# A change to a kernel

A Trainium2 kernel in raw Bass. Each change is traced through the code before it is run; then its result is given, and at the end why.

## The inputs

The reference program's inputs, by name, type and shape:

~~~text
x: float32 [16, 1024, 512]
ctx_768: float32 [16, 64, 384]
L0_xattn_Wq: float32 [512, 512]
L0_xattn_Wk: float32 [384, 512]
L0_xattn_Wv: float32 [384, 512]
L0_xattn_Wo: float32 [512, 512]
L0_xattn_bo: float32 [512]
L0_ffn_gate_w: bfloat16 [32, 512]
L0_ffn_bias: float32 [32]
L0_ffn_W1: bfloat16 [32, 512, 256]
L0_ffn_W3: bfloat16 [32, 512, 256]
L0_ffn_W2: bfloat16 [32, 256, 512]
L0_ffn_sw1: bfloat16 [256, 512]
L0_ffn_sw3: bfloat16 [256, 512]
L0_ffn_sw2: bfloat16 [512, 256]
~~~

## The kernel

This version passes the check below. Parts that the changes do not touch are left out, as marked.

~~~python
import math
from contextlib import ExitStack
import concourse.bass as bass
from concourse import mybir
F32 = mybir.dt.float32
F32R = mybir.dt.float32r
F16 = mybir.dt.float16
BF16 = mybir.dt.bfloat16
I32 = mybir.dt.int32
U32 = mybir.dt.uint32
ALU = mybir.AluOpType
ACT = mybir.ActivationFunctionType
AX = mybir.AxisListType
P = 128
# ... lines 15 to 19 left out
E, TOP, CAP, I = 32, 4, 512, 256
TOKENS = B * S
TILES = TOKENS // P
GROUPS = TILES // 4
TPB = S // P
SLOTS = E * CAP
KI = I // P
ROW = D + E
PAD = CAP
LINE = 16
EPS = 1e-5
SKIP = float(1 << 20)
TOPSLOT = float(1 << 22)
ABSENT, TAKEN = -3.0e38, 3.0e38
LN2 = math.log(2.0)
GUESS_SCALE, GUESS_BIAS = -0.5 * LN2 / 2.0 ** 23, 0.5 * LN2 * (127.0 - 0.0435)
CENTRE = 1.0 + 1.7e-4
EXPONENT = 0x7F800000
P_SCALE, M_TOP = 2.0 ** 12, 2.0 ** 14
XRING = 5
PAIRB = B // 2
X_LOAD, LN1_SUM, LN1_SQUARE, ROOTS, XT_LOAD, XT_SPLIT, SCORES, MIX, X1 = 2, 3, 4, 6, 6, 7, 8, 9, 10
X2, LOGITS, FFN_UP, FFN_DOWN = 13, 14, 17, 19
# ... lines 43 to 48 stand in the diff
    return t if 0 <= t < TILES else None
def group_at(n, lag):
    g = (n - lag) // 4
    return g if (n - lag) % 4 == 0 and 0 <= g < GROUPS else None
def pair_at(n, lag):
    q = (n - lag) // 2
    return q if (n - lag) % 2 == 0 and 0 <= q < TILES // 2 else None
def roots_at(n):
    k = (n - ROOTS) // 2
    return k if (n - ROOTS) % 2 == 0 and 0 <= k < TILES // 2 + LATER else None
def chunk_at(n, lag):
    b, j = divmod(n - lag, TPB)
    return (b, j) if 0 <= b < B else (None, None)
def kv_job(n):
    for bp in range(PAIRB):
        for q in range(2):
            if n == max(16 * bp - 1, 0) + 4 * q:
                return bp, q
# ... lines 67 to 74 left out
def after(eng, sem, count):
    if count > 0:
        eng.wait_ge(sem, count)
def build(nc, x, xT, ctxT, wqT, wk, wv, wo, bo, gateT, bias, w1, w3, w2, sw1T, sw3T, sw2T, out):
    x2aug = nc.dram_tensor("x2aug", (TOKENS + PAD, ROW), F32, kind="Internal").ap()
    table = nc.dram_tensor("slot_table", (SLOTS, LINE), I32, kind="Internal").ap()
    tokens_and_experts(nc, x, xT, ctxT, wqT, wk, wv, wo, bo, gateT, bias, w1, w3, w2, sw1T, sw3T, sw2T, out, x2aug, table)
def tokens_and_experts(nc, x, xT, ctxT, wqT, wk, wv, wo, bo, gateT, bias, w1, w3, w2, sw1T, sw3T, sw2T, out, x2aug, table):
    stack = ExitStack()
    with stack:
        ident = stack.enter_context(nc.sbuf_tensor("ident", [P, P], F32))
        memory = ExitStack()
        def sb(name, shape, dt):
            return memory.enter_context(nc.sbuf_tensor(name, shape, dt))
        def pb(name):
            return memory.enter_context(nc.psum_tensor(name, [P, 512], F32))
        def sem(name):
            return stack.enter_context(nc.semaphore(name))
# ... lines 93 to 115 left out
        xr = sb("xr", [P, 4 * XRING, D], F32)
# ... lines 117 to 142 left out
        bound = sb("bound", [P, 1], F32)
        power = sb("power", [P, 2], F32)
        m_scale = sb("m_scale", [P, 2], F32)
        o_scale = sb("o_scale", [P, 2], F32)
        lexp = sb("lexp", [P, 4, E], F32)
        score = sb("score", [P, 4, E], F32)
        biased = sb("biased", [P, 4, E + TOP], F32)
        best = sb("best", [P, 4, 8], F32)
        taken = sb("taken", [P, 4, E + TOP], F32)
        member = sb("member", [P, 4, E], BF16)
        before = sb("before", [P, E], BF16)
        gsum = sb("gsum", [P, E], F32)
        wm = sb("wm", [P, 4, E], F32)
        wsum = sb("wsum", [P, 4], F32)
        wr = sb("wr", [P, 4], F32)
        over = sb("over", [P, 4, E], F32)
        x2t_h = sb("x2t_h", [P, 2, KD, 4 * P], F16)
        x2t_l = sb("x2t_l", [P, 2, KD, 4 * P], F16)
# ... lines 161 to 166 stand in the diff
        slot_f = sb("slot_f", [P, 4, 8], F32)
        wfull = sb("wfull", [P, 2, 4, E], F32)
        place = taken[:, :, 0:E]
        S_ps, O_ps, BOUND_ps = [pb("S_ps0"), pb("S_ps1")], pb("O_ps"), pb("BOUND_ps")
        PREP_ps, R_ps, G_ps, U_ps = pb("PREP_ps"), pb("R_ps"), pb("G_ps"), pb("U_ps")
        logit_ps = R_ps[:, 0:4 * E].rearrange("p (i e) -> p i e", i=4)
        rank_ps = R_ps[:, 4 * E:8 * E].rearrange("p (i e) -> p i e", i=4)
        kv_ps = PREP_ps[:, :].rearrange("p (q b j) -> p q b j", q=PAIRS, b=2)
        wk_loaded, wv_loaded, wo_loaded, wq_loaded = sem("wk_loaded"), sem("wv_loaded"), sem("wo_loaded"), sem("wq_loaded")
        bo_loaded, ffn_loaded, down_loaded, fill_stored = sem("bo_loaded"), sem("ffn_loaded"), sem("down_loaded"), sem("fill_stored")
        zero_set, fill_set, const_set, ident_set = sem("zero_set"), sem("fill_set"), sem("const_set"), sem("ident_set")
        head_set, mean_set, wq_ready, bo_hi_set, bo_ready = sem("head_set"), sem("mean_set"), sem("wq_ready"), sem("bo_hi_set"), sem("bo_ready")
        down_ready = sem("token_down_ready")
        zrow = xr[:, 8:10, :].rearrange("p a d -> p (a d)")[:, 0:ROW]
        fill = xr[:, 16:20, :].rearrange("p a d -> p (a d)")[:, 0:SLOTS // P * LINE].bitcast(I32)
        down_raw = xr[:, 11, :].bitcast(BF16).rearrange("p (c d) -> p c d", c=KI)
        bo_raw = xr[0:33, 12, :]
        mean_q = xr[:, 13, 0:PAIRS]
        x_loaded = [[sem(f"x_loaded{g}_{k}") for k in range(2)] for g in range(XRING)]
        xt_loaded = [sem(f"xt_loaded{r}") for r in range(2)]
        ctx_loaded = sem("ctx_loaded")
        out_stored = [[sem(f"out_stored{g}_{k}") for k in range(2)] for g in range(XRING)]
# ... lines 189 to 194 stand in the diff
        max_done, below_done, sum_done, rsum_done = sem("max_done"), sem("below_done"), sem("sum_done"), sem("rsum_done")
        exp_done, p_hi, x2_done, x2_hi = sem("exp_done"), sem("p_hi"), sem("x2_done"), sem("x2_hi")
        prob_done = sem("prob_done")
        p_lo, x1_done, x2_lo = sem("p_lo"), sem("x1_done"), sem("x2_lo")
        sum1_done, shift1_done, var1, shift2_done, var2 = sem("sum1_done"), sem("shift1_done"), sem("var1"), sem("shift2_done"), sem("var2")
        wasted = sem("wasted")
        mv_set, root, guessed = sem("mv_set"), sem("root"), sem("guessed")
        maxima, v_max_done, bound_set, bound_done, scale_step = (sem("maxima"), sem("v_max_done"), sem("bound_set"),
                                                                 sem("bound_done"), sem("scale_step"))
        scaled = sem("scaled")
        kv_done, kv_read = sem("kv_done"), sem("kv_read")
        prep_done, prep_hi, prep_lo = sem("prep_done"), sem("prep_hi"), sem("prep_lo")
        g_done, u_done = sem("g_done"), sem("u_done")
        g_free, u_free = sem("g_free"), sem("u_free")
        th_done, ht_hi, ht_lo = sem("th_done"), sem("ht_hi"), sem("ht_lo")
        lexp_done, lexp_plus, score_done, biased_done = sem("lexp_done"), sem("lexp_plus"), sem("score_done"), sem("biased_done")
        best_done, cut_done, mark_done, member_done = sem("best_done"), sem("cut_done"), sem("mark_done"), sem("member_done")
        counted, rank_done, rank_read = sem("counted"), sem("rank_done"), sem("rank_read")
        weigh, w_ready = sem("weigh"), sem("w_ready")
        over_done, placed, spread, slots_ready = sem("over_done"), sem("placed"), sem("spread"), sem("slots_ready")
        passed = sem("passed")
# ... lines 216 to 224 left out
        def x_pair(g, k):
            r = 4 * (g % XRING) + 2 * k
            return xr[:, r:r + 2, :]
        def x_tile(t):
            return xr[:, t % (4 * XRING), :]
        memory.close()
        (load_weights, experts_sync, experts_gpsimd, experts_tensor, experts_scalar,
         experts_vector) = experts(nc, stack, ident, w1, w3, w2, out, x2aug, table)
        with nc.Block() as block:
            @block.sync
            def _(sp):
# ... lines 236 to 238 left out
                def load_tokens(g, k):
                    r = g % XRING
                    after(sp, out_stored[r][k], (g // XRING) * 16)
# ... lines 242 to 252 left out
                def set_up():
# ... lines 254 to 274 left out
                    sp.dma_start(table.rearrange("(e p c) l -> p e (c l)", e=E, p=P),
                                 fill.rearrange("p (e c) -> p e c", e=E)).then_inc(fill_stored, 16)
                def step(n):
# ... lines 278 to 285 left out
                    if t is not None:
                        sp.wait_ge(x2_done, t + 1)
                        sp.dma_start(x2_tiles[t][:, 0:D], x2[:, t % 2, :]).then_inc(x2_stored[t % 2], 16)
                        g, i = t // 4, t % 4
                        after(sp, u_done, g * 4 - 6)
# ... lines 291 to 294 left out
                    if t is not None:
                        after(sp, o_done, t - 1)
# ... lines 297 to 299 left out
                    for k in range(2):
                        g = group_at(n, OUT + k)
                        if g is not None:
                            sp.wait_ge(g_free, g * 4 + 3 + k)
                            sp.wait_ge(u_free, g * 4 + 3 + k)
                            sp.dma_start(out_pairs[2 * g + k], x_pair(g, k)).then_inc(out_stored[g % XRING][k], 16)
                    q = pair_at(n, X_LOAD)
                    if q is not None and q >= 4:
                        load_tokens(q // 2, q % 2)
                    g = group_at(n, W_STORE)
                    if g is not None:
                        sp.wait_ge(w_ready, g + 1)
                        sp.dma_start(w_groups[g][:, :, D:ROW], wfull[:, g % 2]).then_inc(w_stored[g % 2], 16)
                    for e in range(EARLY_SETS):
                        if n == TILES + 8 + 2 * e:
                            sp.wait_ge(prep_done, B * 8)
                            load_weights(sp, e)
                    for e in range(EARLY_SETS, WEIGHT_SETS):
                        if n == TILES + 14 + (e - EARLY_SETS) // 3:
                            sp.wait_ge(scores_done, TILES)
                            sp.wait_ge(o_done, TILES)
                            load_weights(sp, e)
                set_up()
                for n in range(STEPS):
# ... lines 324 to 332 stand in the diff
                    b = t // TPB
                    if t % TPB == 0:
                        pe.wait_ge(prep_hi, b * 8 + 4)
                        pe.wait_ge(prep_lo, b * 8 + 4)
                    pe.wait_ge(xt_hi, t + 1)
                    pe.wait_ge(xt_lo, t + 1)
                    after(pe, exp_done, t - 1)
                    m = 0
                    high, low = xt_h[:, t % 2, :, :], xt_l[:, t % 2, :, :]
                    for kc in range(KD):
                        for left, right in ((high, a_h), (high, a_l), (low, a_h)):
                            last = pe.matmul(S_ps[t % 2][:, :], left[:, kc, :], right[:, b % 2, kc, :],
                                             start=(m == 0), stop=(m == 3 * KD - 1))
                            m += 1
                    last.then_inc(scores_done, 1)
                def mix(t):
                    b = t // TPB
                    if t % TPB == 0:
# ... lines 351 to 360 left out
                    last.then_inc(o_done, 1)
# ... lines 362 to 385 left out
                def down_tile(bank, i):
                    m = 0
                    for c in range(KI):
                        for part in (ht_h, ht_l):
# ... lines 390 to 447 left out
                def step(n):
# ... lines 449 to 463 left out
                    for c in range(2):
                        g = group_at(n, FFN_UP + c)
                        if g is not None:
                            after(pe, g_free, g * 4 + c)
                            up_half(G_ps, 0, g, c).then_inc(g_done, 1)
                            after(pe, u_free, g * 4 + c)
                            up_half(U_ps, I, g, c).then_inc(u_done, 1)
                    for j in range(2):
                        g = group_at(n, FFN_DOWN + j)
                        if g is not None:
                            if g == 0 and j == 0:
                                pe.wait_ge(down_ready, 1)
                            pe.wait_ge(ht_hi, g * 2 + 2)
                            pe.wait_ge(ht_lo, g * 2 + 2)
                            pe.wait_ge(g_free, g * 4 + 2 + j)
                            down_tile(G_ps, 2 * j).then_inc(g_done, 1)
                            pe.wait_ge(u_free, g * 4 + 2 + j)
                            down_tile(U_ps, 2 * j + 1).then_inc(u_done, 1)
# ... lines 482 to 484 left out
                    g = group_at(n, MEMBERS)
# ... lines 486 to 489 left out
                pe.wait_ge(exp_done, TILES)
                pe.wait_ge(x1_done, TILES)
                pe.wait_ge(scale_step, PAIRB * 5)
                pe.wait_ge(prep_lo, B * 8)
                pe.wait_ge(rank_read, GROUPS)
                pe.wait_ge(g_free, GROUPS * 4)
                pe.wait_ge(u_free, GROUPS * 4)
                experts_tensor(pe)
            @block.scalar
            def _(act):
                def moments(n):
                    t = at(n, LN1_SUM)
                    if t is not None:
                        r = slice(t % 2, t % 2 + 1)
                        act.wait_ge(x_loaded[t // 4 % XRING][t % 4 // 2], (t // 4 // XRING) * 16 + 16)
# ... lines 505 to 535 left out
                def step(n):
# ... lines 537 to 550 left out
                    if b is not None:
# ... lines 552 to 555 left out
                        else:
                            after(act, o_done, b * TPB - TPB)
# ... lines 558 to 561 left out
                    if t is not None:
# ... lines 563 to 565 left out
                        after(act, x2_stored[t % 2], t // 2 * 16)
# ... lines 567 to 573 left out
                    if m is not None:
# ... lines 575 to 577 left out
                        act.activation(rs[:, m % 2].rearrange("p w i -> p (w i)"), nt[:, 0, :].bitcast(I32), ACT.Exp,
# ... lines 579 to 593 left out
                    g = group_at(n, ROUTE)
# ... lines 595 to 614 left out
                    if (n - FFN_UP) % 4 > 1 or not 0 <= n - FFN_UP < TILES:
                        moments(n)
                        moments2(n)
                    for c in range(2):
                        g = group_at(n, FFN_UP + c)
                        if g is not None:
                            act.wait_ge(g_done, g * 4 + c + 1)
                            after(act, ht_lo, g * 2 + c)
                            act.activation(hid[:, :], G_ps[:, :], ACT.Tanh, scale=0.5).then_inc(th_done, 1)
# ... lines 624 to 626 left out
                            after(act, u_done, g * 4)
                            act.activation(ht_h[:, c, :], hid[:, :], ACT.Copy).then_inc(ht_hi, 1)
                for n in range(STEPS):
                    step(n)
                act.wait_ge(kv_done, PAIRB * 2)
                act.wait_ge(o_done, TILES)
                act.wait_ge(xt_lo, TILES)
                for r in range(2):
                    act.wait_ge(x2_stored[r], TILES // 2 * 16)
                    act.wait_ge(w_stored[r], GROUPS // 2 * 16)
                for r in range(XRING):
                    for k in range(2):
                        act.wait_ge(out_stored[r][k], len(range(r, GROUPS, XRING)) * 16)
                act.wait_ge(ident_set, 2)
                experts_scalar(act)
            @block.gpsimd
            def _(pool):
                def file(t, first, end):
# ... lines 645 to 650 stand in the diff
                            pool.wait_ge(const_set, 11)
                        pool.wait_ge(slots_ready, 2 * g + 2)
                        pool.sem_inc(passed, 1)
                    for q in range(first, end):
                        pool.indirect_dma_start(
                            table, bass.IndirectOffsetOnAxis(ap=slot[:, g % 2, i, q:q + 1], axis=0),
                            tok_line[:, g % 2, i, :], None, bounds_check=SLOTS - 1, oob_is_err=False).then_inc(scattered[g % 2], 16)
                def step(n):
                    t = at(n, XT_SPLIT)
                    if t is not None:
                        pool.wait_ge(xt_hi, t + 1)
                        after(pool, scores_done, t - 1)
                        pool.tensor_tensor(xt_l[:, t % 2, :, :], xt[:, t % 2, :, :], xt_h[:, t % 2, :, :].bitcast(F32),
# ... lines 664 to 670 stand in the diff
                            pool.tensor_tensor(ht_l[:, c, :], hid[:, :], ht_h[:, c, :].bitcast(F32),
                                               ALU.subtract).then_inc(ht_lo, 1)
                    file(at(n, TABLE), 0, 2)
                    file(at(n, TABLE), 2, TOP)
                    t = at(n, SCORES)
                    if t is not None:
                        pool.wait_ge(rsum_done, t + 1)
                        pool.tensor_tensor(prob[:, t % 2, :, :], prob[:, t % 2, :, :],
                                           rsum[:, :].unsqueeze(2).to_broadcast([P, H, SKV]), ALU.mult).then_inc(prob_done, 1)
                pool.memset(zrow, 0.0).then_inc(zero_set, 1)
                pool.memset(kbd[:, :, :, :], 0.0).then_inc(zero_set, 1)
                pool.memset(vbd[:, :, :, :], 0.0).then_inc(zero_set, 1)
                pool.memset(ident[:, :], 0.0).then_inc(ident_set, 1)
                pool.wait_ge(ident_set, 1)
                pool.affine_select(out=ident[:, :], in_=ident[:, :], compare_op=ALU.not_equal, fill=1.0,
                                   base=0, pattern=[[-1, P]], channel_multiplier=1).then_inc(ident_set, 1)
                pool.iota(fill.rearrange("p (e c l) -> p e c l", e=E, l=LINE), [[0, E], [1, CAP // P], [0, LINE]], base=TOKENS,
                          channel_multiplier=CAP // P).then_inc(fill_set, 1)
                pool.memset(earlier[:, :], 0.0).then_inc(const_set, 1)
                pool.wait_ge(const_set, 1)
                pool.affine_select(out=earlier[:, :], in_=earlier[:, :], compare_op=ALU.is_ge, fill=1.0,
                                   base=0, pattern=[[-1, P]], channel_multiplier=1).then_inc(const_set, 1)
                pool.memset(ones[:, :], 1.0).then_inc(const_set, 1)
                pool.memset(first_slot[:, :], -TOPSLOT).then_inc(const_set, 1)
                pool.wait_ge(const_set, 4)
                pool.iota(first_slot[0:1, :], [[CAP, E]], base=0, channel_multiplier=0,
                          allow_small_or_imprecise_dtypes=True).then_inc(const_set, 1)
                pool.memset(before[:, :], 0.0).then_inc(const_set, 1)
                pool.memset(guess_bias[:, :], GUESS_BIAS).then_inc(const_set, 1)
                pool.memset(ones_f[:, :], 1.0).then_inc(const_set, 1)
                pool.memset(bo_max[:, :], 0.0).then_inc(const_set, 1)
                pool.iota(end_slot[:, :], [[CAP, E]], base=int(CAP - TOPSLOT), channel_multiplier=0,
                          allow_small_or_imprecise_dtypes=True).then_inc(const_set, 1)
# ... lines 704 to 719 stand in the diff
                    m = roots_at(n)
                    if m is None:
                        return
                    r, later = m % 2, m - LATER
                    half, whole = nt[:, 1, :], nt[:, 0, :]
                    y = rs[:, r].rearrange("p w i -> p (w i)")
                    if k == 0:
                        if m < TILES // 2:
                            dve.wait_ge(var1, 2 * m + 2)
                            after(dve, exp_done, 2 * m - 2)
                        if later >= 0:
                            dve.wait_ge(var2, 2 * later + 2)
                            after(dve, x2_done, 2 * later - 2)
                    if k < NEWTON:
                        after(dve, root, m * NEWTON + k)
                    if k == 0:
                        after(dve, guessed, m)
                        dve.tensor_scalar(whole, mv[:, r, :, :, 1].rearrange("p w i -> p (w i)"), EPS, None, ALU.add).then_inc(root, 1)
# ... lines 738 to 765 left out
                def scales(bp):
                    r, k = slice(bp % 2, bp % 2 + 1), bp * 5
                    tiles = bp * 2 * TPB
                    dve.wait_ge(bound_done, bp + 1)
                    after(dve, prep_hi, (bp - 1) * 16)
                    after(dve, prep_lo, (bp - 1) * 16)
                    after(dve, x1_done, tiles - 2 * TPB)
                    dve.tensor_scalar(power[:, 0:1], BOUND_ps[:, 0:1], 2.0 ** -90, None, ALU.max).then_inc(scale_step, 1)
                    dve.wait_ge(scale_step, k + 1)
                    dve.tensor_scalar(power[:, 0:1].bitcast(I32), power[:, 0:1].bitcast(I32), EXPONENT, None,
                                      ALU.bitwise_and).then_inc(scale_step, 1)
                    dve.wait_ge(scale_step, k + 2)
                    dve.reciprocal(power[:, 1:2], power[:, 0:1]).then_inc(scale_step, 1)
                    dve.wait_ge(scale_step, k + 3)
                    dve.tensor_scalar(m_scale[:, r], power[:, 1:2], M_TOP, None, ALU.mult).then_inc(scale_step, 1)
                    dve.tensor_scalar(o_scale[:, r], power[:, 0:1], 1.0 / (M_TOP * P_SCALE), None,
                                      ALU.mult).then_inc(scale_step, 1)
                def gate(g, c):
                    dve.wait_ge(th_done, g * 2 + c + 1)
                    dve.scalar_tensor_tensor(hid[:, :], hid[:, :], 1.0, G_ps[:, :], ALU.add, ALU.mult).then_inc(g_free, 1)
                def hidden(g, c):
# ... lines 787 to 792 stand in the diff
                    dve.scalar_tensor_tensor(o, bank[:, :], 0.5, o, ALU.mult, ALU.add).then_inc(free, 1)
                def route_sigmoid(g):
                    dve.wait_ge(lexp_plus, g + 1)
                    after(dve, weigh, g * 4)
                    dve.reciprocal(score[:, :, :], lexp[:, :, :]).then_inc(score_done, 1)
                def route_bias(g):
                    if g == 0:
                        dve.wait_ge(ffn_loaded, 4 * 16)
                    dve.wait_ge(score_done, g + 1)
                    after(dve, mark_done, g * 4)
                    dve.tensor_tensor(biased[:, :, 0:E], score[:, :, :],
                                      bias_sb[:, :].unsqueeze(1).to_broadcast([P, 4, E]), ALU.add).then_inc(biased_done, 1)
                def route_best(g):
                    dve.wait_ge(biased_done, g + 1)
                    after(dve, mark_done, g * 4)
                    dve.sem_inc(passed, 1)
                    for i in range(4):
                        dve.max(best[:, i, :], biased[:, i, 0:E]).then_inc(best_done, 1)
                def route_cut(g):
                    dve.wait_ge(best_done, g * 4 + 4)
                    dve.memset(best[:, :, TOP:8], ABSENT).then_inc(cut_done, 1)
                def route_mark(g):
                    dve.wait_ge(cut_done, g + 1)
                    after(dve, member_done, g)
                    dve.sem_inc(passed, 1)
# ... lines 818 to 834 left out
                def weigh_ops(g, k):
# ... lines 836 to 846 left out
                    else:
                        after(dve, w_stored[g % 2], (g // 2) * 16)
# ... lines 849 to 857 left out
                def slot_rank(g):
                    dve.wait_ge(over_done, g + 1)
                    dve.scalar_tensor_tensor(place[:, :, :], over[:, :, :], -SKIP, rank_ps, ALU.mult,
                                             ALU.subtract).then_inc(rank_read, 1)
                def slot_place(g):
                    dve.wait_ge(rank_read, g + 1)
                    dve.tensor_tensor(over[:, :, :], place[:, :, :], member[:, :, :], ALU.mult).then_inc(placed, 1)
                def slot_spread(g):
                    dve.wait_ge(placed, g + 1)
                    after(dve, slots_ready, 2 * g)
                    dve.sem_inc(passed, 1)
                    for i in range(4):
                        dve.max(slot_f[:, i, :], over[:, i, :]).then_inc(spread, 1)
                def slot_list(g):
                    dve.wait_ge(spread, g * 4 + 4)
                    after(dve, scattered[g % 2], (g // 2) * 256)
                    dve.tensor_copy(tok_line[:, g % 2], tok[:, 4 * g:4 * g + 4].unsqueeze(2).to_broadcast([P, 4, LINE])).then_inc(slots_ready, 1)
                    dve.tensor_scalar(slot[:, g % 2, :, :], slot_f[:, :, 0:TOP], -1.0, TOPSLOT, ALU.mult,
                                      ALU.add).then_inc(slots_ready, 1)
                def step(n):
                    s8, s9, s10, s13 = at(n, SCORES), at(n, MIX), at(n, X1), at(n, X2)
                    early, members = group_at(n, ROUTE), group_at(n, MEMBERS)
                    slots, weights = group_at(n, SLOTS_AT), group_at(n, WEIGHTS)
# ... lines 881 to 886 stand in the diff
                    if slots is not None:
                        slot_place(slots)
                    roots(n, 0)
                    b, j = chunk_at(n, 2)
                    if b is not None:
                        dve.wait_ge(prep_hi, b * 8 + j + 1)
                        if j < KD:
                            dve.tensor_tensor(a_l[:, b % 2, j, :], prep_bank(b, j)[:, :], a_h[:, b % 2, j, :].bitcast(F32),
                                              ALU.subtract).then_inc(prep_lo, 1)
                        else:
                            dve.scalar_tensor_tensor(m_l[:, b % 2, j - KD, :], prep_bank(b, j)[:, :],
                                                     m_scale[:, b // 2 % 2:b // 2 % 2 + 1], m_h[:, b % 2, j - KD, :],
                                                     ALU.mult, ALU.subtract).then_inc(prep_lo, 1)
                    if members is not None:
                        route_before(members)
                        route_member(members)
                    if slots is not None:
                        slot_spread(slots)
                    if slots is not None:
                        slot_list(slots)
                    if s13 is not None:
                        dve.wait_ge(x2_hi, s13 + 1)
                        after(dve, x2_turned, s13 * 32)
                        dve.tensor_tensor(x2_l[:, :], x2[:, s13 % 2, :], x2_h[:, :], ALU.subtract).then_inc(x2_lo, 1)
# ... lines 911 to 919 left out
                    if s8 is not None:
                        dve.wait_ge(max_done, s8 + 1)
                        dve.tensor_tensor(heads, heads, top_s[:, :].unsqueeze(2).to_broadcast([P, H, SKV]),
                                          ALU.subtract).then_inc(below_done, 1)
# ... lines 924 to 926 left out
                    if s9 is not None:
                        dve.wait_ge(p_hi, s9 + 1)
                        after(dve, p_turned, s9 * 32)
                        dve.scalar_tensor_tensor(p_l[:, :], prob[:, s9 % 2, :, :].rearrange("p h j -> p (h j)"), P_SCALE,
                                                 p_h[:, :], ALU.mult, ALU.subtract).then_inc(p_lo, 1)
# ... lines 932 to 938 left out
                    if s10 is not None:
                        dve.wait_ge(o_done, s10 + 1)
# ... lines 941 to 962 left out
                    for j in range(2):
                        if down[j] is not None:
                            residual(down[j], j, G_ps, g_done, g_free)
# ... lines 966 to 972 left out
                    for j in range(2):
                        if down[j] is not None:
                            residual(down[j], j, U_ps, u_done, u_free)
# ... lines 976 to 994 left out
                for c in range(PAIRS):
                    dve.tensor_scalar(wqc[:, c, :], wqc[:, c, :], mean_q[:, c:c + 1], None,
                                      ALU.subtract).then_inc(wq_ready, 1)
                for n in range(STEPS):
                    if n == 3:
# ... lines 1000 to 1002 left out
                                          apply_absolute_value=True).then_inc(maxima, 1)
                        dve.wait_ge(maxima, 1)
                        dve.wait_ge(bo_hi_set, 2)
                        dve.tensor_tensor(bo_parts[32:33, :], bo_raw[32:33], bo_parts[32:33, :].bitcast(F32),
                                          ALU.subtract).then_inc(bo_ready, 1)
                    step(n)
                dve.wait_ge(u_done, GROUPS * 4)
                dve.wait_ge(o_done, TILES)
                dve.wait_ge(xt_lo, TILES)
                for r in range(2):
                    dve.wait_ge(x2_stored[r], TILES // 2 * 16)
                    dve.wait_ge(w_stored[r], GROUPS // 2 * 16)
                for r in range(XRING):
                    for k in range(2):
                        dve.wait_ge(out_stored[r][k], len(range(r, GROUPS, XRING)) * 16)
                experts_vector(dve)
CHUNKS = CAP // P
# ... lines 1020 to 1025 stand in the diff
        step(lambda lag, n=n: n - lag if 0 <= n - lag < E else None)
def experts(nc, stack, ident, w1, w3, w2, out, x2aug, table):
    def sb(name, shape, dt):
        return stack.enter_context(nc.sbuf_tensor(name, shape, dt))
    def pb(name):
        return stack.enter_context(nc.psum_tensor(name, [P, 512], F32))
    def sem(name):
        return stack.enter_context(nc.semaphore(f"experts_{name}"))
    up_w = sb("up_w", [P, 4, KD, 2 * I], BF16)
# ... lines 1035 to 1041 stand in the diff
    xe_h = sb("xe_h", [P, TURNED, KD, CAP], F16)
    xe_l = sb("xe_l", [P, TURNED, KD, CAP], F16)
    the = sb("the", [P, 2, CAP], F32)
    gte = sb("gte", [P, 2, CAP], F32)
    hie = sb("hie", [P, 2, CAP], F32)
# ... lines 1047 to 1058 stand in the diff
    added = sem("added")
    passed = sem("passed")
    ident_ready = sem("ident_ready")
    t_done, t_hi, t_lo = sem("t_done"), sem("t_hi"), sem("t_lo")
    ge_done, ue_done, y_done = sem("ge_done"), sem("ue_done"), sem("y_done")
    down_ready, the_done, he_hi = sem("down_ready"), sem("the_done"), sem("he_hi")
    gte_done, hie_done, he_lo, y_read = sem("gte_done"), sem("hie_done"), sem("he_lo"), sem("y_read")
# ... lines 1066 to 1071 stand in the diff
    def down_set(e):
        r = e % WEIGHT_SETS
        return down_raw[:, r] if r < EARLY_SETS else down_more[:, r - EARLY_SETS]
    def load_weights(sp, e):
        r = e % WEIGHT_SETS
        if e >= WEIGHT_SETS:
            sp.wait_ge(ue_done, 2 * (e - WEIGHT_SETS) + 2)
        for n in range(2):
            sp.dma_start(up_set(e)[:, :, n * I:(n + 1) * I], up_src[n][e]).then_inc(set_loaded[r], 16)
# ... lines 1081 to 1096 stand in the diff
                pool.sem_inc(passed, 1)
            for c in range(CHUNKS):
# ... lines 1099 to 1105 stand in the diff
                pool.wait_ge(added, e * 64)
                pool.sem_inc(passed, 1)
            for c in range(CHUNKS):
# ... lines 1109 to 1115 stand in the diff
            e = at(SCATTER)
            if e is not None:
                scatter(e)
# ... lines 1119 to 1126 stand in the diff
        def up_half(bank, e, w0, c):
            n = 0
            for kc in range(KD):
                for part in (xe_h, xe_l):
                    last = pe.matmul(bank[:, :], up_set(e)[:, kc, w0 + c * P:w0 + (c + 1) * P],
                                     part[:, e % TURNED, kc, :], start=(n == 0), stop=(n == 2 * KD - 1))
                    n += 1
            return last
        def up(e, c):
            if c == 0:
                pe.wait_ge(set_loaded[e % WEIGHT_SETS], (e // WEIGHT_SETS) * 48 + 48)
                pe.wait_ge(t_hi, e * CHUNKS + CHUNKS)
                pe.wait_ge(t_lo, e * CHUNKS + CHUNKS)
            if e:
                pe.wait_ge(gte_done, (e - 1) * 2 + c + 1)
            up_half(GE_ps[c], e, 0, c).then_inc(ge_done, 1)
            if e:
                pe.wait_ge(hie_done, (e - 1) * 2 + c + 1)
            up_half(UE_ps[c], e, I, c).then_inc(ue_done, 1)
        def turn(e, i):
            if e == 0:
                pe.wait_ge(first_rows[i], 16)
            elif i == 0:
                pe.wait_ge(gathered[e % RING], (e // RING + (e % RING > 0)) * 64)
            if e * CHUNKS + i >= 2:
                pe.wait_ge(t_hi, e * CHUNKS + i - 1)
                pe.wait_ge(t_lo, e * CHUNKS + i - 1)
            for kc in range(KD):
                last = pe.transpose(TE_ps[i % 2][:, kc * P:(kc + 1) * P].bitcast(F32R),
                                    rows[:, e % RING, i, kc * P:(kc + 1) * P], ident_r[:, :])
            last.then_inc(t_done, 1)
        def down(e, i):
# ... lines 1159 to 1162 left out
            if e * CHUNKS + i >= 2:
                pe.wait_ge(y_read, e * CHUNKS + i - 1)
# ... lines 1165 to 1193 left out
    def experts_scalar(act):
# ... lines 1195 to 1199 left out
        def widen_down(e):
            act.wait_ge(set_loaded[e % WEIGHT_SETS], (e // WEIGHT_SETS) * 48 + 48)
            if e >= 2:
                act.wait_ge(y_done, (e - 2) * CHUNKS + CHUNKS)
            act.activation(down_w[:, e % 2, :, :], down_set(e), ACT.Copy).then_inc(down_ready, 1)
        def hidden_hi(e, c):
            act.wait_ge(hie_done, e * 2 + c + 1)
            if e >= 2:
                act.wait_ge(y_done, (e - 2) * CHUNKS + CHUNKS)
            act.activation(he_h[:, e % 2, c, :], hie[:, c, :], ACT.Copy).then_inc(he_hi, 1)
        def turned_hi(e, i):
            act.wait_ge(t_done, e * CHUNKS + i + 1)
# ... lines 1212 to 1233 left out
    def experts_vector(dve):
# ... lines 1235 to 1246 left out
        def hidden_lo(e, c):
            dve.wait_ge(he_hi, e * 2 + c + 1)
            dve.tensor_tensor(he_l[:, e % 2, c, :], hie[:, c, :], he_h[:, e % 2, c, :].bitcast(F32),
                              ALU.subtract).then_inc(he_lo, 1)
        def turned_lo(e, i):
            dve.wait_ge(t_hi, e * CHUNKS + i + 1)
            dst = (slice(None), e % TURNED, slice(None), slice(i * P, (i + 1) * P))
            dve.tensor_tensor(xe_l[dst], TE_ps[i % 2][:, :].rearrange("p (c t) -> p c t", c=KD), xe_h[dst],
                              ALU.subtract).then_inc(t_lo, 1)
        def weighted(e, i):
            if i == 0 and e >= 4:
                dve.wait_ge(added, (e - 3) * 64)
            dve.wait_ge(y_done, e * CHUNKS + i + 1)
            w = rows[:, e % RING, i, :].bitcast(F32)[:, D + e:D + e + 1]
            dve.tensor_scalar(ye[:, e % 4, i, :], YE_ps[i % 2][:, :], w, None, ALU.mult).then_inc(y_read, 1)
        def step(at):
# ... lines 1263 to 1268 left out
            if u is not None:
                hidden_lo(u, 0)
# ... lines 1271 to 1284 left out
            if u is not None:
                hidden_lo(u, 1)
# ... lines 1287 to 1289 left out
    return load_weights, experts_sync, experts_gpsimd, experts_tensor, experts_scalar, experts_vector
def kernel(**inputs):
# ... lines 1292 to 1297 left out
    arrays = {
        "x": x,
        "xT": x.reshape(TILES, P, KD, P).transpose(0, 3, 2, 1),
# ... lines 1301 to 1322 left out
~~~

## The check

Each version is built for the chip and then run in the instruction-level simulator with its race detector on. The run must end, and the outputs must be finite and agree with the reference within bounds. A version can fail by a data race, a semaphore race, a deadlock, NaN or inf, wrong values, a read of memory that it has not written, or a refusal by the build. The simulator fills memory that was never written with NaN and refuses most reads of bytes that still belong to an earlier tile. The race detector takes semaphore waits and drains, with what follows from them, as order. Queue order serves between TensorE's matmuls and transposes, except in the row-tile case below; on another engine it does not order a compute instruction's write after an earlier compute instruction's read, whatever the distance. It also counts as data races, when nothing orders them, two engines on one PSUM bank and 32-partition quadrant, reads included; two matmuls from different row tiles of one tiling mode into one bank and quadrant; and two Pool instructions in which different Q7 cores both read or both write the same 16 partitions, the cores being counted from each operand's start partition. A wait on an engine's compute instruction covers its earlier compute instructions. Most reads of SBUF or PSUM bytes last written under another tensor's name are refused, padding included.

## Change 1, to the kernel above

~~~diff
--- before.py
+++ after.py
@@ -43,6 +43,8 @@
 ROUTE, MEMBERS, SLOTS_AT, WEIGHTS, OUT, W_STORE, TABLE = 17, 18, 19, 20, 20, 21, 20
 STEPS = TILES - 4 + TABLE + 4
 NEWTON = 7
+LAST = GROUPS - 1
+DVE_LOWS = GROUPS - 2
 LATER = 3
 def at(n, lag):
     t = n - lag
@@ -161,6 +163,7 @@
         hid = sb("hid", [P, 4 * P], F32)
         ht_h = sb("ht_h", [P, KI, 4 * P], F32R)
         ht_l = sb("ht_l", [P, KI, 4 * P], F32R)
+        far_list = sb("far_list", [P, (E - NEAR) * CHUNKS * LINE - 16], I32)
         tok = sb("tok", [P, TILES], I32)
         tok_line = sb("tok_line", [P, 2, 4, LINE], I32)
         slot = sb("slot", [P, 2, 4, TOP], I32)
@@ -189,6 +192,7 @@
         x2_stored = [sem(f"x2_stored{g}") for g in range(2)]
         w_stored = [sem(f"w_stored{g}") for g in range(2)]
         scattered = [sem(f"scattered{g}") for g in range(2)]
+        filed = [sem(f"filed{q}") for q in range(TOP)]
         xt_hi, xt_lo = sem("xt_hi"), sem("xt_lo")
         scores_done, p_turned, o_done = sem("scores_done"), sem("p_turned"), sem("o_done")
         x2_turned, logits_done = sem("x2_turned"), sem("logits_done")
@@ -324,9 +328,9 @@
                     step(n)
                 for r in range(2):
                     sp.wait_ge(w_stored[r], GROUPS // 2 * 16)
-                for r in range(2):
-                    sp.wait_ge(scattered[r], GROUPS // 2 * 256)
-                experts_sync(sp)
+                sp.wait_ge(scattered[0], GROUPS // 2 * 256)
+                sp.wait_ge(scattered[1], (GROUPS // 2 - 1) * 256)
+                experts_sync(sp, filed)
             @block.tensor
             def _(pe):
                 def scores(t):
@@ -645,6 +649,8 @@
                     if t is None:
                         return
                     g, i = t // 4, t % 4
+                    if g == LAST:
+                        return
                     if i == 0 and first == 0:
                         if g == 0:
                             pool.wait_ge(fill_stored, (2 * PAD // P + 1) * 16)
@@ -664,7 +670,7 @@
                                            ALU.subtract).then_inc(xt_lo, 1)
                     for c in range(2):
                         g = group_at(n, FFN_UP + c + 1)
-                        if g is not None:
+                        if g is not None and g < DVE_LOWS:
                             pool.wait_ge(ht_hi, g * 2 + c + 1)
                             after(pool, g_done, g * 4)
                             after(pool, u_done, g * 4)
@@ -704,16 +710,21 @@
                 pool.iota(tok[:, :], [[P, TILES]], base=0, channel_multiplier=1).then_inc(const_set, 1)
                 for n in range(STEPS):
                     step(n)
-                for r in range(2):
-                    pool.wait_ge(scattered[r], GROUPS // 2 * 256)
-                pool.wait_ge(o_done, TILES)
-                for r in range(2):
-                    pool.wait_ge(x2_stored[r], TILES // 2 * 16)
-                    pool.wait_ge(w_stored[r], GROUPS // 2 * 16)
-                for r in range(XRING):
-                    for k in range(2):
-                        pool.wait_ge(out_stored[r][k], len(range(r, GROUPS, XRING)) * 16)
-                experts_gpsimd(pool)
+                def file_last(q):
+                    if q == 0:
+                        pool.wait_ge(slots_ready, 2 * LAST + 2)
+                        pool.sem_inc(passed, 1)
+                    for i in range(4):
+                        pool.indirect_dma_start(
+                            table, bass.IndirectOffsetOnAxis(ap=slot[:, LAST % 2, i, q:q + 1], axis=0),
+                            tok_line[:, LAST % 2, i, :], None, bounds_check=SLOTS - 1, oob_is_err=False).then_inc(filed[q], 16)
+                    if q == 1:
+                        pool.wait_ge(o_done, TILES)
+                        for r in range(2):
+                            pool.wait_ge(x2_stored[r], TILES // 2 * 16)
+                            pool.wait_ge(w_stored[r], GROUPS // 2 * 16)
+                experts_gpsimd(pool, file_last, [(out_stored[r][k], len(range(r, GROUPS, XRING)) * 16)
+                                                 for r in range(XRING) for k in range(2)])
             @block.vector
             def _(dve):
                 def roots(n, k):
@@ -787,6 +798,11 @@
                     dve.wait_ge(u_done, g * 4 + c + 1)
                     dve.wait_ge(g_free, g * 4 + c + 1)
                     dve.tensor_tensor(hid[:, :], hid[:, :], U_ps[:, :], ALU.mult).then_inc(u_free, 1)
+                def hidden_lo(g, c):
+                    dve.wait_ge(ht_hi, g * 2 + c + 1)
+                    after(dve, g_done, g * 4)
+                    after(dve, u_done, g * 4)
+                    dve.tensor_tensor(ht_l[:, c, :], hid[:, :], ht_h[:, c, :].bitcast(F32), ALU.subtract).then_inc(ht_lo, 1)
                 def residual(g, j, bank, done, free):
                     o = x_tile(g * 4 + 2 * j + (1 if bank is U_ps else 0))
                     dve.wait_ge(done, g * 4 + 3 + j)
@@ -881,6 +897,10 @@
                     heads = S_ps[n % 2][:, :].rearrange("p (h j) -> p h j", h=H)
                     up = [group_at(n, FFN_UP + c) for c in range(2)]
                     down = [group_at(n, FFN_DOWN + j) for j in range(2)]
+                    for c in range(2):
+                        g = group_at(n, FFN_UP + c + 1)
+                        if g is not None and g >= DVE_LOWS:
+                            hidden_lo(g, c)
                     if members is not None:
                         route_mark(members)
                         route_count(members)
@@ -1020,6 +1040,7 @@
 RING = 6
 TURNED = 2
 WEIGHT_SETS, EARLY_SETS = 10, 4
+NEAR = 12
 GATHER, TURN, UP, DOWN, SCATTER = 0, 1, 2, 3, 5
 def expert_steps(step):
     for n in range(E + SCATTER):
@@ -1035,7 +1056,8 @@
     down_raw = sb("down_raw", [P, 4, KI, D], BF16)
     ident_r = sb("ident_r", [P, P], F32R)
     down_w = sb("down_w", [P, 2, KI, D], F32R)
-    weights_rest = sb("weights_rest", [P, 3072 - 128 - 2048], F32)
+    idx_near = sb("idx_near", [P, NEAR, CHUNKS, LINE], I32)
+    weights_rest = sb("weights_rest", [P, 3072 - 128 - 2048 - NEAR * CHUNKS * LINE], F32)
     up_more = sb("up_more", [P, WEIGHT_SETS - EARLY_SETS, KD, 2 * I], BF16)
     down_more = sb("down_more", [P, WEIGHT_SETS - EARLY_SETS, KI, D], BF16)
     rows = sb("rows", [P, RING, CHUNKS, ROW], F32R)
@@ -1047,12 +1069,12 @@
     he_h = sb("he_h", [P, 2, KI, CAP], F32R)
     he_l = sb("he_l", [P, 2, KI, CAP], F32R)
     ye = sb("ye", [P, 4, CHUNKS, D], F32)
-    idx = sb("idx", [P, E, CHUNKS, LINE], I32)
+    idx_far = sb("idx_far", [P, E - NEAR, CHUNKS, LINE], I32)
     TE_ps = [pb(f"TE_ps{n}") for n in range(2)]
     GE_ps = [pb(f"GE_ps{n}") for n in range(KI)]
     UE_ps = [pb(f"UE_ps{n}") for n in range(KI)]
     YE_ps = [pb(f"YE_ps{n}") for n in range(2)]
-    idx_loaded, idx_first = sem("idx_loaded"), sem("idx_first")
+    idx_loaded, idx_rest = [sem(f"idx_loaded{q}") for q in range(TOP)], sem("idx_rest")
     set_loaded = [sem(f"set_loaded{n}") for n in range(WEIGHT_SETS)]
     gathered = [sem(f"gathered{n}") for n in range(RING)]
     first_rows = [sem(f"first_rows{n}") for n in range(CHUNKS)]
@@ -1066,6 +1088,8 @@
     up_src = [w.rearrange("e (c p) i -> e p c i", p=P) for w in (w1, w3)]
     down_src = w2.rearrange("e (c p) d -> e p c d", p=P)
     table_src = table.rearrange("(e p c) l -> p e c l", e=E, p=P)
+    def index(e, c):
+        return idx_near[:, e, c, 0:1] if e < NEAR else idx_far[:, e - NEAR, c, 0:1]
     def up_set(e):
         r = e % WEIGHT_SETS
         return up_w[:, r] if r < EARLY_SETS else up_more[:, r - EARLY_SETS]
@@ -1081,16 +1105,26 @@
         if e >= WEIGHT_SETS:
             sp.wait_ge(down_ready, e - WEIGHT_SETS + 1)
         sp.dma_start(down_set(e), down_src[e]).then_inc(set_loaded[r], 16)
-    def experts_sync(sp):
-        sp.dma_start(idx[:, 0:2, :, :], table_src[:, 0:2, :, :]).then_inc(idx_first, 16)
-        sp.dma_start(idx[:, 2:E, :, :], table_src[:, 2:E, :, :]).then_inc(idx_loaded, 16)
+    def experts_sync(sp, filed):
+        for q in range(TOP):
+            sp.wait_ge(filed[q], 64)
+            to = q + 1 if q < TOP - 1 else NEAR
+            sp.dma_start(idx_near[:, q:to, :, :], table_src[:, q:to, :, :]).then_inc(idx_loaded[q], 16)
+        sp.dma_start(idx_far[:, :, :, :], table_src[:, NEAR:E, :, :]).then_inc(idx_rest, 16)
         for e in range(WEIGHT_SETS, E):
             load_weights(sp, e)
-    def experts_gpsimd(pool):
+    def experts_gpsimd(pool, file_last, out_stored):
         def gather(e):
             r = e % RING
-            if e == 2:
-                pool.wait_ge(idx_loaded, 16)
+            if e < TOP:
+                pool.wait_ge(idx_loaded[e], 16)
+                pool.sem_inc(passed, 1)
+            if e == NEAR:
+                pool.wait_ge(idx_rest, 16)
+                pool.sem_inc(passed, 1)
+            if e == RING - 1:
+                for landed_rows, count in out_stored:
+                    pool.wait_ge(landed_rows, count)
                 pool.sem_inc(passed, 1)
             if e >= RING:
                 pool.wait_ge(y_read, (e - RING + 1) * CHUNKS)
@@ -1099,7 +1133,7 @@
                 landed = gathered[r] if e else first_rows[c]
                 pool.indirect_dma_start(
                     rows[:, r, c, :].bitcast(F32), None, x2aug,
-                    bass.IndirectOffsetOnAxis(ap=idx[:, e, c, 0:1], axis=0),
+                    bass.IndirectOffsetOnAxis(ap=index(e, c), axis=0),
                     bounds_check=TOKENS + PAD - 1, oob_is_err=False).then_inc(landed, 16)
         def scatter(e):
             if e:
@@ -1109,7 +1143,7 @@
                 pool.wait_ge(y_read, e * CHUNKS + c + 1)
                 pool.sem_inc(passed, 1)
                 pool.indirect_dma_start(
-                    out, bass.IndirectOffsetOnAxis(ap=idx[:, e, c, 0:1], axis=0),
+                    out, bass.IndirectOffsetOnAxis(ap=index(e, c), axis=0),
                     ye[:, e % 4, c, :], None, bounds_check=TOKENS + PAD - 1, oob_is_err=True,
                     compute_op=ALU.add).then_inc(added, 16)
         def step(at):
@@ -1119,8 +1153,10 @@
             e = at(GATHER)
             if e is not None:
                 gather(e)
-        pool.wait_ge(idx_first, 16)
-        pool.sem_inc(passed, 1)
+                if e + 2 < TOP:
+                    file_last(e + 2)
+        file_last(0)
+        file_last(1)
         expert_steps(step)
         pool.wait_ge(added, E * 64)
     def experts_tensor(pe):
~~~

### Trace

1. The hunks in order.
 - Constants `LAST = GROUPS - 1`, `DVE_LOWS = GROUPS - 2`.
 - Padding tensor `far_list`, 20·4·16−16 = 1264 int32, between `ht_l` and `tok`.
 - Four semaphores `filed`.
 - SP's tail: `scattered[1]` lowered by 256, `experts_sync(sp, filed)`.
 - Pool's `file` skips group LAST.
 - Pool's `ht_l` subtract stops at DVE_LOWS.
 - Pool's tail: waits removed, `file_last` added.
 - DVE `hidden_lo`, called at the head of `step`.
 - `NEAR = 12`; `idx` becomes `idx_near` (768 words, cut from `weights_rest`) and `idx_far` (1280 words).
 - `idx_loaded` per q, `idx_rest`, `index(e, c)`.
 - `experts_sync` loads in five pieces.
 - `gather` waits per expert, with `out_stored` moved to e = 5; `file_last(2)` and `file_last(3)` run inside the expert steps.

2. Counts on the scatter semaphores. Group g issues 16 DMAs of 16, so 256. GROUPS is used as even, so LAST is odd, and `scattered[1]` reaches (GROUPS//2−1)·256, which is SP's new wait. DVE's `slot_list(LAST)` waits `(g // 2) * 256`, the same number, and it needs no scatter of LAST itself. Each `filed[q]` gets 4·16 = 64, and SP waits for 64. Every count is reachable.

3. `hidden_lo`, deadlock? For g = GROUPS−2, c = 0, it runs at the head of DVE step 4g+18 and needs `ht_hi` 2g+1. ACT issues that copy in step 4g+17, after the tanh of the same step and the DVE work on `hid`. Lines 624-626 and 966-972 are unprinted; `up` is formed with `FFN_UP + c`, which points to step 4g+17. ACT's tanh for c = 1 waits `ht_lo` 2g+1, given by DVE at the head of step 4g+18. For c = 1 the head of step 4g+19 gives `ht_lo` 2g+2, which PE's down at FFN_DOWN = 19 needs; DVE's residual comes later in that step. No loop appears.

4. Two engines now increment `ht_lo`: can a wait be met by the wrong one? The first DVE increment follows `ht_hi` 2g+1, whose ACT copy follows `after(act, ht_lo, g * 2 + c)` at c = 0, value 2·DVE_LOWS. That value needs all of Pool's increments, so the two sets are ordered.

5. Data of the moved subtract. `ht_l[:, c]` was last read by PE's down of the previous group; `after(dve, g_done, g * 4)` and `u_done` cover both banks. The next writer of `hid` is ACT's tanh behind `ht_lo`. Both inputs are SBUF tensors over all 128 partitions, so they start in one quadrant, and the form equals the expert-phase `he_l` subtract on DVE. It is legal.

6. Pool and SP order at the tail. Pool: `file_last(0)`, `file_last(1)` with the o_done, x2_stored and w_stored waits, then step 0: `gather(0)` on `idx_loaded[0]`, `file_last(2)`; step 1: `gather(1)`, `file_last(3)`; step 2: `gather(2)`; step 3: `gather(3)`. SP: `filed[0]`, load expert 0, `filed[1]`, load 1, `filed[2]`, load 2, `filed[3]`, load 3 to 11, then `idx_far`. `gather(2)` needs `filed[2]`, issued two steps earlier. Gather 4 rides on `idx_loaded[3]`, and gather 12 waits for `idx_rest`. No cycle.

7. SP reads expert q's table lines while scatters of ranks above q may be in flight. Is that a race? `dve.max` lists largest first, and `slot = TOPSLOT - value`, so rank 0 is the smallest slot. Slots grow by CAP per expert, hence rank q holds the token's (q+1)-th smallest valid expert, at least q. A full expert's value drops by SKIP = 2^20, giving a slot beyond SLOTS−1, which is skipped; it sorts behind valid ones and only moves those to lower ranks. Non-members give 0 and slot 2^22, also skipped. Therefore expert e is written only by ranks at most e: for e = 0, only `filed[0]`; e = 1, ranks 0 and 1; e = 2, ranks up to 2. The later scatters touch no byte of the lines being read. That the scatters already run unordered against one another on `table` shows that overlap is judged on addresses actually written.

8. `gather` now writes rows slots 0 to 4 before Pool waits for `out_stored`. Does `xr` lie there? In bytes after `ident`: 36864 for the first weight block, `up_more` to 61440, `down_more` to 73728, `rows` 8704 per slot to 125952, with slot 5 from 117248. `ye` ends at 203776 and `idx_far` at 208896. The size of `far_list`, 5120−64, suggests that it is laid against `idx_far`. The tensors from `bound` to `ht_l` sum to about 30460, so they would begin near 173380. `xr` (40960 bytes) then starts at 132420 minus the unprinted lines 117-142, and clears slot 4 if those hold at most about 15 KiB. The lines are left out, so placement cannot be proved; the wait at e = RING−1 fits it.

9. Other readers of the bytes under slots 0 to 4. `idx_loaded[0]` follows SP's program, which waited for the last `g_free`, `u_free`, `w_ready`, `o_done` and `scores_done`. So last-group FFN reads and residuals are finished before `gather(0)`. The same chain protects the new `idx_near` write over early-phase bytes.

10. `scatter(0)` runs in step 5 before `gather(5)`, hence before Pool's `out_stored` waits. Does it add into `out` too early? It waits `y_read` ≥ 1, and DVE reaches that only after its own `out_stored` waits ahead of `experts_vector`. Order holds transitively.

11. `idx_far` against `slot`, `tok_line`, `tok`. Its DMA follows all four `filed` waits, so the scatters that read `slot` and `tok_line` have landed, and DVE's reads of `tok` precede `slots_ready`. Bytes at the end of `ht_l`, if covered, were read before the last `g_free` and `u_free`, which SP waited for.

12. Names and shapes. `idx_near[:, q:to]` is [128, 1, 4, 16] for q below 3 and [128, 9, 4, 16] for q = 3, matching `table_src`; `idx_far` takes 20 experts. Every index is written under its own name before `index(e, c)` reads it. `weights_rest` keeps 128 words. The expert phase totals 208896+512 = 209408 bytes against about 212,800, about 3,400 to spare; phase one cannot be totalled.

13. Weighing. No printed line gives a fault. The riskiest new access is the early table read, closed by the ascending slot order plus `sp.wait_ge(filed[q], 64)`; second is the deferred `out_stored` wait, which rests on unseen layout. A pass is expected; a data race on `xr` would be the likeliest failure.

Verdict before the run: it passes the check (chance of passing: 80 in 100).

### Result

The version passed the check.

## Why change 1 passed

A near version read memory that it had not written, or went out of bounds:

~~~text
RuntimeError: Attempt to read data for sbuf tensor tok_line (id: 79) accessed memory that's potentially conflicting with
  - idx (line 1048, 
~~~

From that version to this one (the hunks that bear on the fault; 5 others are left out):

~~~diff
--- before.py
+++ after.py
@@ -164,4 +164,5 @@
         ht_h = sb("ht_h", [P, KI, 4 * P], F32R)
         ht_l = sb("ht_l", [P, KI, 4 * P], F32R)
+        far_list = sb("far_list", [P, (E - NEAR) * CHUNKS * LINE - 16], I32)
         tok = sb("tok", [P, TILES], I32)
         tok_line = sb("tok_line", [P, 2, 4, LINE], I32)
@@ -1055,5 +1057,6 @@
     ident_r = sb("ident_r", [P, P], F32R)
     down_w = sb("down_w", [P, 2, KI, D], F32R)
-    weights_rest = sb("weights_rest", [P, 3072 - 128 - 2048], F32)
+    idx_near = sb("idx_near", [P, NEAR, CHUNKS, LINE], I32)
+    weights_rest = sb("weights_rest", [P, 3072 - 128 - 2048 - NEAR * CHUNKS * LINE], F32)
     up_more = sb("up_more", [P, WEIGHT_SETS - EARLY_SETS, KD, 2 * I], BF16)
     down_more = sb("down_more", [P, WEIGHT_SETS - EARLY_SETS, KI, D], BF16)
@@ -1086,4 +1089,6 @@
     down_src = w2.rearrange("e (c p) d -> e p c d", p=P)
     table_src = table.rearrange("(e p c) l -> p e c l", e=E, p=P)
+    def index(e, c):
+        return idx_near[:, e, c, 0:1] if e < NEAR else idx_far[:, e - NEAR, c, 0:1]
     def up_set(e):
         r = e % WEIGHT_SETS
@@ -1125,5 +1134,5 @@
                 pool.indirect_dma_start(
                     rows[:, r, c, :].bitcast(F32), None, x2aug,
-                    bass.IndirectOffsetOnAxis(ap=idx[:, e, c, 0:1], axis=0),
+                    bass.IndirectOffsetOnAxis(ap=index(e, c), axis=0),
                     bounds_check=TOKENS + PAD - 1, oob_is_err=False).then_inc(landed, 16)
         def scatter(e):
~~~

The version holds because expert index lists no longer land on bytes that the last group's scatters still read. Table loads now start while `file_last(2)` and `file_last(3)` are still to be issued, and those read `slot[:, LAST % 2, i, q:q + 1]` and `tok_line[:, LAST % 2, i, :]`.

In the near version the lists were still one tensor, `idx`, as its `gather` line shows; its load lines are not printed. The message says that a read of `tok_line` met bytes "potentially conflicting with" `idx`: the two names share SBUF bytes, and a later scatter read `tok_line` after an `idx` load had claimed them. The message does not name which load and which scatter met.

Here the early loads go to `idx_near`, cut out of `weights_rest`. Only `idx_far` remains at the end, and its `dma_start` stands after the loop whose last wait is `sp.wait_ge(filed[q], 64)` for q = 3, so all 16 scatters of the last group have landed. `far_list` adds 1264 words before `tok`, shifting the later small tensors.

The rule comes from the check: most reads of SBUF or PSUM bytes last written under another tensor's name are refused. In the kernel before the change, SP waited for all of `scattered` before any `idx` load.

On a chip. No chip run of this version is shown, and a pass in the simulator leaves that open.

The trace in hindsight. The forecast was right. Step 11 settles `idx_far`: its load follows all four `filed` waits. `idx_near` is loaded before the last scatters, and the SP waits of step 9 do not cover those; there it is the layout of step 8 that counts, since `idx_near` lies in the first weight block and `tok_line` is allocated after `xr`. The trace never compared those two.

Step 8 rested on left-out lines 117-142 and on a guessed layout; the pass settles its doubt about `xr` under rows slots 0 to 4 for the simulator only. Step 3 also leaned on unprinted lines.

Step 13 ranked the early table read first. The near version broke elsewhere, on `tok_line` against `idx`, which step 11 had closed for `idx_far` alone, without ranking it among the risks.

To carry over. When a load is moved ahead of the last readers of an earlier phase, check which old tensors lie under its destination, and that every read of them, including DMAs issued later, is ordered before the load.
